# A change to a kernel

A Trainium2 kernel in raw Bass. Each change is traced through the code before it is run; then its result is given, and at the end why.

## The inputs

From the reference program:

~~~python
kernel_name = 'mk_cond_resid_d4_seqx_r4_aca9e0'
~~~

The reference program's inputs, by name, type and shape:

~~~text
x: float32 [64, 64, 512]
itok_B_1_198: int32 [64]
itok_B_0_7: int32 [64]
fside_8xS_0: float32 [8, 64]
L0_cond_weights: float32 [200, 64, 64]
L1_cond_weights: float32 [8, 64, 64]
L2_cond_weights: float32 [8, 64, 64]
L3_cond_Wg: float32 [512, 2048]
L3_cond_Wu: float32 [512, 2048]
L3_cond_Wd: float32 [2048, 512]
L3_cond_Ag: float32 [8, 512, 16]
L3_cond_Bg: float32 [8, 16, 2048]
L3_cond_Au: float32 [8, 512, 16]
L3_cond_Bu: float32 [8, 16, 2048]
L3_cond_Ad: float32 [8, 2048, 16]
L3_cond_Bd: float32 [8, 16, 512]
~~~

## The kernel

This version passes the check below. Parts that the changes do not touch are left out, as marked.

~~~python
from contextlib import ExitStack
import concourse.bass as bass
from concourse import mybir
F32 = mybir.dt.float32
F32R = mybir.dt.float32r
I32 = mybir.dt.int32
U32 = mybir.dt.uint32
ALU = mybir.AluOpType
ACT = mybir.ActivationFunctionType
P = 128
SAMPLES, C, T = 64, 64, 512
ADAPTERS, RANK = 8, 16
HIDDEN = 2048
KC = T // P
BLOCKS = HIDDEN // P
PAIRS = SAMPLES // 2
QUARTERS = 4
QP = PAIRS // QUARTERS
TP = QP // 2
TOK = TP * P
SUPER = BLOCKS // 2
UNITS = BLOCKS + 1
A11, S1, A12, S2, A22_T3, S3, A22 = range(7)
S4 = A22_T3
KH = 2 * TOK
# ... lines 26 to 35 stand in the diff
BDN_AT = 14
# ... lines 37 to 42 stand in the diff
            return ctx.enter_context(nc.sbuf_tensor(name, shape, dt))
        def bank(name):
            return ctx.enter_context(nc.psum_tensor(name, [P, 512], F32))
        def sem(name):
            return ctx.enter_context(nc.semaphore(name))
        xo_hi = sb("xo_hi", [P, 7, KH], F32R)
        xo_lo = sb("xo_lo", [P, 7, KH], F32R)
        acc = sb("acc", [P, 2, QP, T])
# ... lines 51 to 61 stand in the diff
        up0 = sb("up0", [P, TOK])
        up1 = sb("up1", [P, TOK])
        h_hi = sb("h_hi", [P, 2, 2, TOK], F32R)
        h_lo = sb("h_lo", [P, 2, 2, TOK], F32R)
        st_hi = sb("st_hi", [P, 4, WH])
        st_lo = sb("st_lo", [P, 7, WH])
# ... lines 68 to 91 left out
        px = bank("px")
        py = bank("py")
# ... lines 94 to 99 stand in the diff
            return ap.bitcast(F32)
        def part(ap):
            return ap.bitcast(F32R)
# ... lines 103 to 117 left out
        a2_raw = [acc[:, 1, i:i + 2, :].rearrange("p a n -> p (a n)") for i in (0, 6)]
        s_raw = {S1: acc[:, 1, 2:4, :].rearrange("p a n -> p (a n)"), S2: acc[:, 1, 4:6, :].rearrange("p a n -> p (a n)"),
                 S3: vacc[:, :, :].rearrange("p a n -> p (a n)"),
                 S4: wd_raw[:, :, :].rearrange("p a n -> p (a n)")[:, 0:KH]}
        layer_banks = pd + [px, py, pv, pz]
        turn_banks = [py, pv, py, pv]
# ... lines 124 to 131 stand in the diff
        consts = sem("consts")
        pool_step = sem("pool_step")
# ... lines 134 to 144 left out
        pick_made = sem("pick_made")
# ... lines 146 to 156 left out
        o_a2_kept = sem("o_a2_kept")
        o_s1_sum = sem("o_s1_sum")
# ... lines 159 to 166 stand in the diff
        turn_kept = sem("turn_kept")
        s1_summed = sem("s1_summed")
        s2_summed = sem("s2_summed")
        turn_summed = sem("turn_summed")
        turn_hi = sem("turn_hi")
        turn_lo_v = sem("turn_lo_v")
        turn_lo_p = sem("turn_lo_p")
# ... lines 174 to 179 left out
        layer_add = sem("layer_add")
        raw_in = sem("raw_in")
# ... lines 182 to 187 stand in the diff
        b_got_in = [sem(f"b_got_in{t}") for t in range(2)]
        p1_mm = sem("p1_mm")
        p5_mm = sem("p5_mm")
        p6_mm = sem("p6_mm")
        p2_mm = sem("p2_mm")
        p7_mm = sem("p7_mm")
        p3_mm = sem("p3_mm")
        lora22_mm = sem("lora22_mm")
        p4_mm = sem("p4_mm")
        s1_kept = sem("s1_kept")
        s5_kept = sem("s5_kept")
        s2_kept = sem("s2_kept")
        c11_done = sem("c11_done")
        u3_done = sem("u3_done")
        c12_done = sem("c12_done")
        c22_done = sem("c22_done")
        c21_kept = sem("c21_kept")
        silu0_done = sem("silu0_done")
        h_done = [sem(f"h_done{t}") for t in range(2)]
        h_hi_done = [sem(f"h_hi_done{t}") for t in range(2)]
        h_lo_done = [sem(f"h_lo_done{t}") for t in range(2)]
        down_half = sem("down_half")
        down_mm = sem("down_mm")
        down_add = sem("down_add")
        ua_hi_done = sem("ua_hi_done")
        ua_done = sem("ua_done")
# ... lines 214 to 224 left out
        def phase(q, m, t):
            return q * 2 * SUPER + 2 * m + t
        def blocks_done(q, b):
            return q * BLOCKS + b + 1
# ... lines 229 to 254 left out
        def parts_at(q, b):
            return turn_at(q, b - 1)
        def turns(q, j):
            return TP * q + j + 1
        def piece_at(q, b):
            return b + 2 if q == 0 and b + 2 < PIECES else None
        def piece(k):
            if k == 0:
                return slice(0, 4), slice(0, 2 * BW)
# ... lines 264 to 270 stand in the diff
            return [v[:, 0, :], v[:, 1, :]]
        def st_hi_of(lo):
            if lo == 0:
                return part(st_hi[:, :, :])
            return v[:, :, :].rearrange("p a n -> p (a n)")[:, 0:3 * WH].rearrange("p (k n) -> p k n", k=3)
        @block.sync
        def _(sp):
            def load_x(q, t):
                src = x[16 * q + 8 * t:16 * q + 8 * t + 8].rearrange("(q s) c t -> (s c) q t", s=2)
# ... lines 280 to 284 left out
            def next_weights(n):
                for g in range(4):
                    sp.wait_ge(w_done[g], n + 2)
                load_weights(n + 2)
# ... lines 289 to 302 stand in the diff
                sp.wait_ge(b_lo_done, k + 1)
                for g, st in enumerate((st_hi, st_lo)):
# ... lines 305 to 311 stand in the diff
                    sp.dma_start(xops[g, lo:hi, :, first:first + P].rearrange("k p n -> p k n"),
                                 st[:, :, c * P:(c + 1) * P]).then_inc(xops_out[lo // 4], 16)
            def store_last_pairs():
                q = QUARTERS - 1
                for p in range(TP, QP):
                    first = 2 * (QP * q + p)
# ... lines 318 to 320 left out
            def store_y(q, t):
                first = 16 * q + 8 * t
# ... lines 323 to 325 left out
            sp.dma_start(ints[:, 0, :], subject.partition_broadcast(P)).then_inc(ints_in, 16)
            sp.dma_start(w2_four, w2_rows.rearrange("p (j n) -> p j n", j=TP)).then_inc(e0_in, 16)
            sp.dma_start(w1_four, w1_pairs.rearrange("p (j n) -> p j n", j=TP)).then_inc(e0_in, 16)
# ... lines 329 to 339 stand in the diff
            for g in range(4):
                sp.wait_ge(w_done[g], 1)
# ... lines 342 to 348 stand in the diff
                n = unit(q, b)
                if b == 0 and q:
# ... lines 351 to 356 stand in the diff
                        load_b(k + 1)
                    store_b(k)
                if b == 2 and q + 1 < QUARTERS:
                    sp.wait_ge(p2_mm, n + 1)
# ... lines 361 to 364 left out
                if parts_at(q, b) is not None:
                    j = parts_at(q, b)
                    for done, (lo, hi) in ((turn_lo_v, (0, 4)), (turn_lo_p, (4, 7))):
                        sp.wait_ge(turn_hi, 2 * turns(q, j) - (hi == 4))
                        store_parts(0, j, lo, hi, st_hi_of(lo).bitcast(F32))
                        sp.wait_ge(done, turns(q, j))
                        store_parts(1, j, lo, hi, st_lo[:, lo:hi, :])
                if (q, b) == (0, BDN_AT - 1):
# ... lines 373 to 381 stand in the diff
                    for done, k in ((p1_mm, A11), (p5_mm, S1), (p6_mm, S2), (p2_mm, A12), (p7_mm, S3), (p3_mm, S4),
                                    (p4_mm, A22)):
# ... lines 384 to 401 stand in the diff
            chain = [0]
# ... lines 403 to 441 left out
            def down_low(n):
                gp.wait_ge(dn_hi_done, n + 1)
                low(wd_lo[:, n % 2, :], wd_raw[:, n % 2, :], wd_hi[:, n % 2, :]).then_inc(dn_done, 1)
            def h_low(q, b, t):
                gp.wait_ge(h_hi_done[t], blocks_done(q, b))
                low(h_lo[:, t, b % 2, :], (g1 if t else g0)[:, :], h_hi[:, t, b % 2, :]).then_inc(h_lo_done[t], 1)
            for q, b in units():
# ... lines 449 to 451 left out
                if (q, b) == (0, BDN_AT):
                    gp.wait_ge(bdn_hi_done, 1)
                    low(bdn_lo[:, :], st_lo[:, 0:2, :].rearrange("p k n -> p (k n)"), bdn_hi[:, :]
# ... lines 455 to 485 stand in the diff
            def copy(dst, src):
                return act.activation(dst, src, ACT.Copy)
# ... lines 488 to 501 stand in the diff
            act.dma_start(ints[:, 1, :], adapter.partition_broadcast(P)).then_inc(ints_in, 16)
# ... lines 503 to 523 left out
            def keep_s1(n):
                act.wait_ge(p1_mm, n + 1)
                copy(g0[:, :], px[:, :]).then_inc(s1_kept, 1)
            def keep_s5(n):
                act.wait_ge(p5_mm, n + 1)
                copy(up1[:, :], py[:, :]).then_inc(s5_kept, 1)
# ... lines 530 to 545 stand in the diff
                    act.wait_ge(bdown_mm, q * QP + TP * t)
                copy(v_parts(q, t)[0], vacc[:, t, :]).then_inc(v_hi_done, 1)
            def ua_high(q, t, m):
                src = ((g0, up0), (g1, up1))[t][m]
                if q:
                    act.wait_ge(down_mm, 5 * (phase(q - 1, SUPER - 1, t) + 1))
                if (t, m) == (0, 0):
                    act.wait_ge(c11_done, unit(q, -1) + 1)
                elif (t, m) == (0, 1):
                    act.wait_ge(c12_done, unit(q, -1) + 1)
                elif (t, m) == (1, 0):
                    act.wait_ge(c21_kept, unit(q, -1) + 1)
# ... lines 558 to 600 stand in the diff
                    act.wait_ge(turn_mm, turns(q, j))
                    if turns(q, j) > 1:
# ... lines 603 to 610 stand in the diff
                if piece_at(q, b) is not None:
                    b_high(piece_at(q, b))
                if (q, b) == (0, BDN_AT):
                    act.wait_ge(bdn_in, 16)
                    copy(bdn_hi[:, :], st_lo[:, 0:2, :].rearrange("p k n -> p (k n)")).then_inc(bdn_hi_done, 1)
                j = parts_at(q, b)
                if j is not None:
                    act.wait_ge(turn_summed, turns(q, j))
# ... lines 619 to 625 stand in the diff
                    act.activation(g0[:, :], g0[:, :], ACT.Silu).then_inc(silu0_done, 1)
                else:
                    ua_high(q, 0, 0)
                i = pair_at(q, b)
                if i is not None:
                    pair = PAIR_ORDER[i]
# ... lines 632 to 638 stand in the diff
                    if b < 2:
                        act.wait_ge(sel_mm, q * QP + TP)
                    else:
                        act.wait_ge(down_mm, 5 * (phase(q, b // 2 - 1, 0) + 1))
# ... lines 643 to 647 left out
                if b >= 0:
                    if b == 0:
                        act.wait_ge(ua_done, 4 * q + 4)
                    else:
                        act.wait_ge(h_lo_done[1], blocks_done(q, b - 1))
                    act.activation(g1[:, :], px[:, :], ACT.Silu).then_inc(c21_kept, 1)
                else:
# ... lines 655 to 661 stand in the diff
                    if b < 2:
                        act.wait_ge(sel_mm, (q + 1) * QP)
                    elif b % 2 == 0:
                        act.wait_ge(down_half, phase(q, b // 2 - 1, 1) + 1)
# ... lines 666 to 675 left out
        def _(dve):
# ... lines 677 to 717 left out
            def tables():
                link(dve.memset(pattern[:, :, :], 0.0))
                for part in range(2):
                    for term in (part, part + 2):
                        dve.tensor_scalar(pattern[:, part, term * RANK:(term + 1) * RANK], r_int2[:, :],
# ... lines 723 to 737 stand in the diff
                dve.tensor_tensor(to(3), raw_w(1), to(1), ALU.subtract).then_inc(t_done, 1)
            def weights_low(n, g):
                lo, hi = GROUPS[g]
                src = w_raw[:, :, g, :] if g < 3 else w_raw[:, 1:2, 3, :]
                dve.wait_ge(w_hi_done[g], n + 1)
                dve.tensor_tensor(wg_lo[:, lo:hi, :], src, wg_hi[:, lo:hi, :], ALU.subtract).then_inc(w_done[g], 1)
# ... lines 744 to 748 left out
            def o_combine(t):
                dve.wait_ge(of_mm, t + 1)
                dve.tensor_tensor(f_four[t], four((pv, py)[t][:, :]), eb_four[t], ALU.add).then_inc(of_add, 1)
# ... lines 752 to 759 stand in the diff
                for j in range(TP):
                    p = q * QP + TP * t + j
                    if p >= TP:
                        dve.wait_ge(sel_mm, p - TP + 1)
                    dve.tensor_tensor(
                        sel[:, j],
                        pattern[:, :, :].unsqueeze(2).to_broadcast([P, 2, 2, 4 * RANK]),
                        onehot[:, 2 * p:2 * p + 2].unsqueeze(1).unsqueeze(3).to_broadcast([P, 2, 2, 4 * RANK]),
                        ALU.mult).then_inc(sel_done, 1)
# ... lines 769 to 807 left out
            for j in range(TP):
                dve.wait_ge(o_a1_hi, j + 1)
                ins = dve.tensor_tensor(
                    xo_lo[:, A11:A12 + 1:2, :].rearrange("p k (c n) -> p k c n", c=2)[:, :, :, j * P:(j + 1) * P],
                    pd[j][:, :].rearrange("p (k c n) -> p k c n", k=2, c=2),
# ... lines 813 to 820 stand in the diff
            dve.wait_ge(o_s1_sum, 2)
            for j in range(TP):
                dve.tensor_tensor(of_pair(s_raw[S2], j), of_pair(s_raw[S1], j), chunks(pd[j][:, 0:WH]), ALU.subtract
                                  ).then_inc(o_s2_sum, 1)
            o_low(S1, s_raw[S1])
            dve.wait_ge(e_out, 2 * 16)
            for j in range(TP):
                dve.tensor_tensor(of_pair(s_raw[S3], j), chunks(pd[j][:, 0:WH]), of_pair(a2_raw[0], j), ALU.subtract
                                  ).then_inc(o_s3_sum, 1)
            o_low(S2, s_raw[S2])
            dve.wait_ge(o_s2_sum, TP)
            for j in range(TP):
# ... lines 833 to 840 stand in the diff
                dve.wait_ge(turn_kept, g)
                dve.tensor_tensor(a(S1), st_a21[:, :], a(A22), ALU.add).then_inc(s1_summed, 1)
                dve.tensor_tensor(a(S3), a(A11), st_a21[:, :], ALU.subtract)
                dve.wait_ge(s1_summed, g)
                dve.tensor_tensor(a(S2), a(S1), a(A11), ALU.subtract).then_inc(s2_summed, 1)
                dve.wait_ge(s2_summed, g)
                dve.tensor_tensor(a(S4), a(A12), a(S2), ALU.subtract).then_inc(turn_summed, 1)
            def token_low(q, j):
# ... lines 849 to 854 stand in the diff
                    dve.wait_ge(down_mm, 5 * d + r + 1)
# ... lines 856 to 868 left out
            def v_mask(q, t):
                first = 2 * (q * QP + TP * t)
# ... lines 871 to 875 left out
            def v_low(q, t):
                dve.wait_ge(v_hi_done, 2 * q + t + 1)
                hi, lo = v_parts(q, t)
                dve.tensor_tensor(lo, vacc[:, t, :], hi, ALU.subtract).then_inc(v_done, 1)
            def finish(q, t, pairs=range(TP)):
                for j in pairs:
                    dve.wait_ge(bdown_mm, q * QP + TP * t + j + 1)
                    dst = acc[:, q % 2, TP * t + j, :]
                    dve.tensor_tensor(dst, finish_bank(q, t, j)[:, :], dst, ALU.add).then_inc(y_add, 1)
            def ua_low(q, t, m, nth):
# ... lines 886 to 891 stand in the diff
                    dve.tensor_tensor(
                        u[:, m, t * TOK:(t + 1) * TOK].rearrange("p (j s c) -> p j s c", j=TP, s=2),
# ... lines 894 to 911 stand in the diff
                    e = made(q, i)
                    dve.wait_ge(e_mm, e)
                    if e > 1:
# ... lines 915 to 945 stand in the diff
                    dve.tensor_tensor(g0[:, :], g0[:, :], up0[:, :], ALU.mult).then_inc(h_done[0], 1)
# ... lines 947 to 970 stand in the diff
                    if last:
                        v_low(q, phase_at[2])
                if b == BLOCKS - 1 and q + 1 < QUARTERS:
# ... lines 974 to 979 left out
        def _(pe):
# ... lines 981 to 1002 left out
            def turn(par, t, j, psum):
                for c in range(KC):
# ... lines 1005 to 1022 stand in the diff
                        if half == 0 and j == 0 and layer:
                            pe.wait_ge(layer_add, layer)
                        if half == 0 and j in (1, 3) and turned:
# ... lines 1026 to 1032 left out
                        else:
                            ins = split_product(pd[j][:, :], [s[:, j * P:(j + 1) * P] for s in hs],
                                                [w[:, half, 0:T] for w in (wd_hi, wd_lo)],
                                                start=(half == 0), stop=(half == 1))
                        if half:
                            ins.then_inc(down_mm, 1)
# ... lines 1039 to 1045 stand in the diff
                        for part, ua in enumerate((h_hi, h_lo)):
                            ins = pe.matmul(psum[:, j * P:(j + 1) * P],
                                            sel[:, j, part].rearrange("p s e -> p (s e)"),
                                            ua[:, t, m, j * P:(j + 1) * P], start=(part == 0), stop=(part == 1))
                    ins.then_inc(sel_mm, 1)
            def finish(q, t):
                pe.wait_ge(v_done, 2 * q + t + 1)
                vs = v_parts(q, t)
                for j in range(TP):
                    cols = slice(j * P, (j + 1) * P)
                    if t and q + 1 < QUARTERS:
                        pe.wait_ge(y_add, q * QP + j + 1)
                    elif t:
                        pe.wait_ge(down_add, added(phase(q, SUPER - 1, 1), j))
                    elif q + 1 == QUARTERS and j == TP - 1:
                        pe.wait_ge(y_add, q * QP + 1)
                    for i, (vp, w) in enumerate(((vs[0], bdn_hi), (vs[0], bdn_lo), (vs[1], bdn_hi))):
                        ins = pe.matmul(finish_bank(q, t, j)[:, :], vp[:, cols], w[:, :], start=(i == 0), stop=(i == 2))
                    ins.then_inc(bdown_mm, 1)
# ... lines 1065 to 1113 left out
            for q, b in units():
# ... lines 1115 to 1118 left out
                first = n == 0
# ... lines 1120 to 1126 stand in the diff
                    pe.wait_ge(o_layer_a, TP + 1)
                if adapters:
                    tokens_ready(q, A11)
                product(px, A11, True, True).then_inc(p1_mm, 1)
# ... lines 1131 to 1147 left out
                if j is not None:
                    pe.wait_ge(layer_add, made(q, 2 * j + 1))
                    pe.wait_ge(down_add, 5 * phases_before(q, b))
                    turn((q + 1) % 2, 0, j, pd[1])
# ... lines 1152 to 1158 stand in the diff
                product(px, S2, False, True).then_inc(p6_mm, 1)
                if i is not None:
# ... lines 1161 to 1164 left out
                if not first:
# ... lines 1166 to 1172 left out
                    ins = product(pz, A12, True, True)
                    if not adapters:
                        pe.wait_ge(b_got_in[0], (q * SUPER + b // 2 + 1) * TP * 16)
# ... lines 1176 to 1182 stand in the diff
                product(px, S3, False, True).then_inc(p7_mm, 1)
                if i is not None:
# ... lines 1185 to 1199 left out
                ins.then_inc(p3_mm, 1)
                if not adapters:
                    pe.wait_ge(c11_done, n + 1)
# ... lines 1203 to 1209 stand in the diff
                ins = product(px, A22, False, True)
                if not adapters:
                    ins = lora(px, b, 0, 1)
# ... lines 1213 to 1287 left out
~~~

## The check

Each version is built for the chip and then run in the instruction-level simulator with its race detector on. The run must end, and the outputs must be finite and agree with the reference within bounds. A version can fail by a data race, a semaphore race, a deadlock, NaN or inf, wrong values, a read of memory that it has not written, or a refusal by the build. The simulator fills memory that was never written with NaN and refuses most reads of bytes that still belong to an earlier tile. The race detector takes semaphore waits and drains, with what follows from them, as order. Queue order serves between TensorE's matmuls and transposes, except in the row-tile case below; on another engine it does not order a compute instruction's write after an earlier compute instruction's read, whatever the distance. It also counts as data races, when nothing orders them, two engines on one PSUM bank and 32-partition quadrant, reads included; two matmuls from different row tiles of one tiling mode into one bank and quadrant; and two Pool instructions in which different Q7 cores both read or both write the same 16 partitions, the cores being counted from each operand's start partition. A wait on an engine's compute instruction covers its earlier compute instructions. Most reads of SBUF or PSUM bytes last written under another tensor's name are refused, padding included.

## Change 1, to the kernel above

~~~diff
--- before.py
+++ after.py
@@ -26,10 +26,12 @@
 WH = 2 * P
 DOWN_COLS = T + P
 GROUPS = ((0, 2), (2, 4), (4, 6), (6, 7))
+HIGH_ORDER = (S1, A22, S2, S3, S4)
+LOW_ORDER = (S1, S2, S3, S4, A22)
 PAIR_ORDER = (0, 4, 1, 5, 2, 6, 3, 7)
 PAIRS_FROM = 3
 TURNS_FROM = 5
-WARM_UP = (8, 1, 9, 4)
+WARM_UP = (14, 4, 9, 4)
 SUBJECTS = 200
 BW = 4 * P
 PIECES = SUPER - 1
@@ -37,6 +39,8 @@
 def cond_resid_kernel(nc, x, subject, adapter, w0_rows, w1_pairs, w2_rows, bias_pairs, w_gu, w_dn, b_rows, bd_rows, out):
     b_table = [nc.dram_tensor(f"b_table{m}", (2 * P, BW), F32).ap() for m in range(SUPER)]
     e_table = nc.dram_tensor("e_table", (2 * ADAPTERS * C, P), F32).ap()
+    wg_parts = nc.dram_tensor("wg_parts", (UNITS, P, 2, 7, WH), F32).ap()
+    wd_parts = nc.dram_tensor("wd_parts", (BLOCKS, P, 2, DOWN_COLS), F32).ap()
     xops = nc.dram_tensor("xops", (2, 7, P, KH), F32).ap()
     with ExitStack() as ctx:
         def sb(name, shape, dt=F32):
@@ -51,11 +55,9 @@
         u = sb("u", [P, 2, 2 * TOK], F32R)
         vacc = sb("vacc", [P, 2, TOK])
         w_raw = sb("w_raw", [P, 2, 4, WH])
-        wg_hi = sb("wg_hi", [P, 7, WH], F32R)
-        wg_lo = sb("wg_lo", [P, 7, WH], F32R)
+        wg = sb("wg", [P, 2, 7, WH], F32R)
         wd_raw = sb("wd_raw", [P, 2, DOWN_COLS])
-        wd_hi = sb("wd_hi", [P, 2, DOWN_COLS], F32R)
-        wd_lo = sb("wd_lo", [P, 2, DOWN_COLS], F32R)
+        wd = sb("wd", [P, 2, 2, DOWN_COLS], F32R)
         b_got = sb("b_got", [P, QP, BW], F32R)
         g0 = sb("g0", [P, TOK])
         g1 = sb("g1", [P, TOK])
@@ -94,6 +96,8 @@
         pz = bank("pz")
         pd = [bank(f"pd{i}") for i in range(4)]
         pv = bank("pv")
+        wg_hi, wg_lo = wg[:, 0], wg[:, 1]
+        wd_hi, wd_lo = wd[:, :, 0], wd[:, :, 1]
         def four(ap):
             return ap.rearrange("p (j n) -> p j n", j=TP)
         def raw(ap):
@@ -124,8 +128,8 @@
         ints_in = sem("ints_in")
         bias_in = sem("bias_in")
         e0_in = sem("e0_in")
-        b_in = [sem(f"b_in{i}") for i in range(PIECES)]
-        b_out = [sem(f"b_out{i}") for i in range(PIECES)]
+        b_in = [sem(f"b_in{i}") for i in range(2)]
+        b_out = [sem(f"b_out{i}") for i in range(2)]
         bdn_in = sem("bdn_in")
         e_out = sem("e_out")
         oe_in = [sem(f"oe_in{i}") for i in range(2)]
@@ -159,8 +163,8 @@
         o_s2_sum = sem("o_s2_sum")
         o_s3_sum = sem("o_s3_sum")
         o_s4_sum = sem("o_s4_sum")
-        o_hi = [sem(f"o_hi{k}") for k in range(7)]
-        o_done = [sem(f"o_done{k}") for k in range(7)]
+        o_hi = sem("o_hi")
+        o_done = sem("o_done")
         x_in = [[sem(f"x_in{p}{t}") for t in range(2)] for p in range(2)]
         y_out = [[sem(f"y_out{p}{t}") for t in range(2)] for p in range(2)]
         turn_mm = sem("turn_mm")
@@ -182,6 +186,10 @@
         t_done = sem("t_done")
         w_hi_done = [sem(f"w_hi_done{g}") for g in range(4)]
         w_done = [sem(f"w_done{g}") for g in range(4)]
+        w_out = [sem(f"w_out{g}") for g in range(4)]
+        w_in = [sem(f"w_in{g}") for g in range(4)]
+        dn_out = [sem(f"dn_out{i}") for i in range(2)]
+        parts_in = [sem(f"parts_in{i}") for i in range(2)]
         dn_in = [sem(f"dn_in{i}") for i in range(2)]
         dn_hi_done = sem("dn_hi_done")
         dn_done = sem("dn_done")
@@ -264,7 +272,9 @@
             first = 2 * (k % 2)
             return slice(first, first + 2), slice((k + 1) * BW, (k + 2) * BW)
         def piece_out(k):
-            return (4 if k == 0 else 2) * 16
+            return 16 * sum(4 if i == 0 else 2 for i in range(k % 2, k + 1, 2))
+        def splits(n):
+            return n + 1 < UNITS
         def v_parts(q, t):
             if q + 1 == QUARTERS:
                 return [u[:, g, t * TOK:(t + 1) * TOK] for g in range(2)]
@@ -289,14 +299,35 @@
             def load_down(n):
                 if n >= 2:
                     sp.wait_ge(dn_done, n - 1)
-                sp.dma_start(wd_raw[:, n % 2, :], w_dn[n % BLOCKS]).then_inc(dn_in[n % 2], 16)
+                sp.dma_start(wd_raw[:, n % 2, :], w_dn[n]).then_inc(dn_in[n % 2], 16)
+            def store_weights(n, g):
+                lo, hi = GROUPS[g]
+                sp.wait_ge(w_done[g], n + 1)
+                sp.dma_start(wg_parts[n, :, :, lo:hi, :], raw(wg[:, :, lo:hi, :])).then_inc(w_out[g], 16)
+            def load_parts(n, g):
+                lo, hi = GROUPS[g]
+                sp.wait_ge((p5_mm, p2_mm, p3_mm, p4_mm)[g], n)
+                sp.dma_start(raw(wg[:, :, lo:hi, :]), wg_parts[n % UNITS, :, :, lo:hi, :]).then_inc(w_in[g], 16)
+            def store_down(b):
+                sp.wait_ge(dn_done, b + 1)
+                sp.dma_start(wd_parts[b], raw(wd[:, b % 2])).then_inc(dn_out[b % 2], 16)
+            def load_down_parts(q, b):
+                d = phase(q, b // 2, 0) - 1
+                for half in range(2):
+                    if q == 1 and b == 0:
+                        sp.wait_ge(dn_out[half], SUPER * 16)
+                    if half:
+                        sp.wait_ge(down_mm, 5 * (d + 1))
+                    else:
+                        sp.wait_ge(down_half, d + 1)
+                    sp.dma_start(raw(wd[:, half]), wd_parts[b + half]).then_inc(parts_in[half], 16)
             def load_b(k):
                 slots, cols = piece(k)
                 for before in range(k):
                     if set(range(7)[piece(before)[0]]) & set(range(7)[slots]):
-                        sp.wait_ge(b_out[before], piece_out(before))
+                        sp.wait_ge(b_out[before % 2], piece_out(before))
                 sp.dma_start(st_lo[:, slots, :].rearrange("p g n -> p (g n)"), b_rows[:, cols]
-                             ).then_inc(b_in[k], 16)
+                             ).then_inc(b_in[k % 2], 16)
             def store_b(k):
                 slots, cols = piece(k)
                 sp.wait_ge(b_hi_done, k + 1)
@@ -305,7 +336,7 @@
                     for m in range(cols.start // BW, cols.stop // BW):
                         first = slots.start + (2 * m if k == 0 else 0)
                         sp.dma_start(b_table[m][g * P:(g + 1) * P, :],
-                                     st[:, first:first + 2, :].rearrange("p g n -> p (g n)")).then_inc(b_out[k], 16)
+                                     st[:, first:first + 2, :].rearrange("p g n -> p (g n)")).then_inc(b_out[k % 2], 16)
             def store_parts(g, j, lo, hi, st):
                 for c in range(2):
                     first = c * TOK + j * P
@@ -329,11 +360,10 @@
             sp.wait_ge(ints_in, 2 * 16)
             sp.wait_ge(e0_in, 2 * 16)
             load_weights(0)
-            sp.wait_ge(pick_made, TP)
             load_x(0, 0)
             load_x(0, 1)
+            load_b(0)
             sp.wait_ge(oe_add, 1)
-            load_b(0)
             for s in range(2):
                 sp.dma_start(e_table[s * ADAPTERS * C:(s + 1) * ADAPTERS * C].rearrange("(j p) n -> p j n", p=P),
                              es_four[:, :, (1 - s) * C:(1 - s) * C + P]).then_inc(e_out, 16)
@@ -342,7 +372,9 @@
             load_weights(1)
             store_b(0)
             load_b(1)
-            sp.wait_ge(o_done[S4], 1)
+            for g in range(4):
+                store_weights(0, g)
+            sp.wait_ge(o_done, LOW_ORDER.index(S4) + 1)
             load_down(0)
             load_down(1)
             for q, b in units():
@@ -351,6 +383,11 @@
                     store_y(q - 1, 0)
                 if b == 1 and q:
                     store_y(q - 1, 1)
+                if q and b % 2 and b > 0:
+                    load_down_parts(q, b - 1)
+                parts = not splits(n) and n + 1 < QUARTERS * UNITS
+                if parts and b < BLOCKS - 1:
+                    load_parts(n + 1, 0)
                 k = piece_at(q, b)
                 if k is not None:
                     if k + 1 < PIECES:
@@ -373,9 +410,12 @@
                     for half in range(2):
                         sp.wait_ge(xops_out[half], TP * 64)
                     sp.dma_start(st_lo[:, 0:2, :].rearrange("p k n -> p (k n)"), bd_rows).then_inc(bdn_in, 16)
-                if b >= 1 and b % 2 and b + 1 < BLOCKS:
-                    load_down(blocks_done(q, b))
-                    load_down(blocks_done(q, b) + 1)
+                if q == 0 and b >= 1 and b % 2:
+                    store_down(b - 1)
+                    store_down(b)
+                    if b + 1 < BLOCKS:
+                        load_down(b + 1)
+                        load_down(b + 2)
                 if b == BLOCKS - 1 and q + 1 < QUARTERS:
                     for half in range(2):
                         sp.wait_ge(xops_out[half], TP * (q + 1) * 64)
@@ -384,18 +424,26 @@
                         sp.wait_ge(done, n + 1)
                         for g, xo in enumerate((xo_hi, xo_lo)):
                             sp.dma_start(raw(xo[:, k, :]), xops[g, k]).then_inc(xop_in[k], 16)
-                    next_weights(n)
-                    load_down(blocks_done(q, b))
-                    load_down(blocks_done(q, b) + 1)
-                elif n + 2 < QUARTERS * UNITS:
-                    next_weights(n)
+                        if k in (S1, A12, S4, A22):
+                            g = (S1, A12, S4, A22).index(k)
+                            if q == 0:
+                                sp.wait_ge(w_out[g], UNITS * 16)
+                            load_parts(n + 1, g)
+                elif parts:
+                    for g in range(1, 4):
+                        load_parts(n + 1, g)
+                elif splits(n):
+                    for g in range(4):
+                        store_weights(n + 1, g)
+                    if n + 2 < UNITS:
+                        next_weights(n)
             store_y(QUARTERS - 1, 0)
             store_last_pairs()
             for t in range(2):
                 for half in range(2):
                     sp.wait_ge(y_out[half][t], (1 + TP if t and half == (QUARTERS - 1) % 2 else 2) * 16)
-            for k in range(PIECES):
-                sp.wait_ge(b_out[k], piece_out(k))
+            for k in range(PIECES - 2, PIECES):
+                sp.wait_ge(b_out[k % 2], piece_out(k))
             sp.wait_ge(e_out, 2 * 16)
         @block.gpsimd
         def _(gp):
@@ -455,31 +503,33 @@
                         ).then_inc(bdn_done, 1)
                 if b == -1:
                     continue
-                if b % 2:
-                    down_low(blocks_done(q, b - 2))
-                    down_low(blocks_done(q, b - 1))
+                if b % 2 and q == 0:
+                    down_low(b - 1)
+                    down_low(b)
                 i = pair_at(q, b + 1)
                 if i is not None:
                     gather_pair(q, i)
                 gathers = b % 2 and (q, b) != (QUARTERS - 1, BLOCKS - 1)
                 m, to_q = ((b + 1) // 2, q) if b + 1 < BLOCKS else (0, q + 1)
                 if gathers:
-                    gp.wait_ge(b_out[max(0, m - 1)], piece_out(max(0, m - 1)))
+                    k = max(0, m - 1)
+                    gp.wait_ge(b_out[k % 2], piece_out(k))
                     gp.wait_ge(p3_mm, n + 1)
                     gather_b(to_q, m, 0, range(0, 2))
-                h_low(q, b, 0)
+                if q == 0:
+                    h_low(q, b, 0)
                 j = parts_at(q, b)
-                if j is not None:
+                if j is not None and q == 0:
                     gp.wait_ge(turn_hi, 2 * turns(q, j))
                     low(part(st_lo[:, 4:7, :]), st_lo[:, 4:7, :], st_hi_of(4)).then_inc(turn_lo_p, 1)
                 if gathers:
                     gather_b(to_q, m, 0, range(2, TP))
-                if b == BLOCKS - 1:
+                if b == BLOCKS - 1 and q == 0:
                     h_low(q, b, 1)
                 if gathers:
                     gp.wait_ge(p4_mm, n + 1)
                     gather_b(to_q, m, 1)
-                if b < BLOCKS - 1:
+                if b < BLOCKS - 1 and q == 0:
                     h_low(q, b, 1)
         @block.scalar
         def _(act):
@@ -488,14 +538,18 @@
             def weights_high(n, g):
                 lo, hi = GROUPS[g]
                 act.wait_ge(t_done, 4 * n + (1, 3, 2, 4)[g])
+                if n:
+                    act.wait_ge(w_out[g], n * 16)
                 src = w_raw[:, :, g, :] if g < 3 else w_raw[:, 1:2, 3, :]
                 copy(wg_hi[:, lo:hi, :], src).then_inc(w_hi_done[g], 1)
             def down_high(n):
                 act.wait_ge(dn_in[n % 2], (n // 2 + 1) * 16)
+                if n >= 2:
+                    act.wait_ge(dn_out[n % 2], n // 2 * 16)
                 copy(wd_hi[:, n % 2, :], wd_raw[:, n % 2, :]).then_inc(dn_hi_done, 1)
             def b_high(k):
                 slots, _ = piece(k)
-                act.wait_ge(b_in[k], 16)
+                act.wait_ge(b_in[k % 2], (k // 2 + 1) * 16)
                 copy(part(st_hi[:, slots, :]), st_lo[:, slots, :]).then_inc(b_hi_done, 1)
             def add_bias(dst, psum, pair):
                 return act.activation(dst, psum, ACT.Identity, bias=bias[:, pair:pair + 1])
@@ -530,16 +584,9 @@
             def keep_s2(n):
                 act.wait_ge(p6_mm, n + 1)
                 copy(up0[:, :], px[:, :]).then_inc(s2_kept, 1)
-            for k, summed in ((S1, o_s1_sum), (S2, o_s2_sum), (S3, o_s3_sum), (S4, o_s4_sum)):
+            def sum_high(k, summed):
                 act.wait_ge(summed, 2 if k == S1 else TP)
-                copy(xo_hi[:, k, :], s_raw[k]).then_inc(o_hi[k], 1)
-                if k == S1:
-                    keep_s1(0)
-                    copy(xo_hi[:, A22, :], a2_raw[1]).then_inc(o_hi[A22], 1)
-                if k == S2:
-                    keep_s5(0)
-                if k == S3:
-                    keep_s2(0)
+                copy(xo_hi[:, k, :], s_raw[k]).then_inc(o_hi, 1)
             def v_high(q, t):
                 act.wait_ge(v_masked, 2 * q + t + 1)
                 if q + 1 < QUARTERS:
@@ -558,43 +605,56 @@
                 else:
                     act.wait_ge(u3_done, unit(q, -1) + 1)
                 copy(h_hi[:, t, m, :], src[:, :]).then_inc(ua_hi_done, 1)
-            def down_highs(q, b):
-                B = q * BLOCKS + b - 1
-                d = phase(q, b // 2 - 1, 1) if b > 1 else phase(q - 1, SUPER - 1, 1)
-                if d >= 0:
-                    act.wait_ge(down_half, d + 1)
-                down_high(B)
-                if d >= 0:
-                    act.wait_ge(down_mm, 5 * (d + 1))
-                down_high(B + 1)
+            sum_high(S1, o_s1_sum)
+            keep_s1(0)
+            copy(xo_hi[:, A22, :], a2_raw[1]).then_inc(o_hi, 1)
+            sum_high(S2, o_s2_sum)
+            keep_s5(0)
+            sum_high(S3, o_s3_sum)
+            weights_high(1, 0)
+            sum_high(S4, o_s4_sum)
+            keep_s2(0)
+            ua_high(0, 0, 0)
+            act.wait_ge(p2_mm, 1)
+            weights_high(1, 1)
+            ua_high(0, 1, 1)
+            ua_high(0, 0, 1)
+            weights_high(1, 2)
+            act.wait_ge(p4_mm, 1)
+            copy(g1[:, :], px[:, :]).then_inc(c21_kept, 1)
+            ua_high(0, 1, 0)
+            weights_high(1, 3)
             for q, b in units():
                 n = unit(q, b)
-                last = n + 1 == QUARTERS * UNITS
-                if b % 2 and b > 1:
-                    down_highs(q, b)
+                if n == 0:
+                    continue
+                if b % 2 and b > 1 and q == 0:
+                    d = phase(q, b // 2 - 1, 1)
+                    act.wait_ge(down_half, d + 1)
+                    down_high(b - 1)
+                    act.wait_ge(down_mm, 5 * (d + 1))
+                    down_high(b)
                 if b == -1 and q:
                     v_high(q - 1, 0)
                 if b == 0:
                     act.wait_ge(ua_done, 4 * q + 2)
-                elif n:
+                else:
                     act.wait_ge(h_lo_done[0], blocks_done(q, b - 1))
-                if n:
-                    keep_s1(n)
+                keep_s1(n)
                 if b == 0:
                     act.wait_ge(ua_done, 4 * q + 4)
-                elif n:
+                else:
                     act.wait_ge(h_done[1], blocks_done(q, b - 1))
-                if n:
-                    keep_s5(n)
-                if not last and b > 1:
+                keep_s5(n)
+                if splits(n) and b > 1:
                     weights_high(n + 1, 0)
-                if b != 0 and n:
+                if b != 0:
                     act.wait_ge(h_done[0], blocks_done(q, b - 1))
-                if n:
-                    keep_s2(n)
-                if b == 1:
-                    down_highs(q, b)
-                if not last and b <= 1:
+                keep_s2(n)
+                if (q, b) == (0, 1):
+                    down_high(0)
+                    down_high(1)
+                if splits(n) and b <= 1:
                     weights_high(n + 1, 0)
                 j = turn_at(q, b)
                 if j is not None:
@@ -603,8 +663,8 @@
                         for half in range(2):
                             act.wait_ge(xops_out[half], (turns(q, j) - 1) * 64)
                     if (q, j) == (0, 0):
-                        for k in range(PIECES):
-                            act.wait_ge(b_out[k], piece_out(k))
+                        for k in range(PIECES - 2, PIECES):
+                            act.wait_ge(b_out[k % 2], piece_out(k))
                     copy(st_lo[:, A11:A12 + 1:2, :], pd[1][:, :].rearrange("p (k n) -> p k n", k=2))
                     copy(st_a21[:, :], pd[3][:, 0:WH])
                     copy(st_lo[:, A22, :], pd[3][:, WH:2 * WH]).then_inc(turn_kept, 1)
@@ -619,7 +679,7 @@
                     copy(st_hi_of(0), st_lo[:, 0:4, :]).then_inc(turn_hi, 1)
                     copy(st_hi_of(4), st_lo[:, 4:7, :]).then_inc(turn_hi, 1)
                 act.wait_ge(p2_mm, n + 1)
-                if not last:
+                if splits(n):
                     weights_high(n + 1, 1)
                 if b >= 0:
                     act.wait_ge(c11_done, n + 1)
@@ -632,7 +692,7 @@
                     act.wait_ge(layer_mm, made(q, i))
                     add_bias(acc[:, (q + 1) % 2, pair, :], pd[0][:, :], (q + 1) * QP + pair).then_inc(layer_add, 1)
                 act.wait_ge(p3_mm, n + 1)
-                if not last:
+                if splits(n):
                     weights_high(n + 1, 2)
                 if b >= 0:
                     act.wait_ge(h_done[0], blocks_done(q, b))
@@ -655,7 +715,7 @@
                     if q:
                         act.wait_ge(h_lo_done[1], blocks_done(q, -1))
                     copy(g1[:, :], px[:, :]).then_inc(c21_kept, 1)
-                if not last:
+                if splits(n):
                     weights_high(n + 1, 3)
                 if b >= 0:
                     act.wait_ge(h_done[1], blocks_done(q, b))
@@ -723,15 +783,10 @@
                                           0.0, None, ALU.is_equal)
                 link(dve.tensor_scalar(onehot[:, :], adf[:, :], p_f[:, 0:1], None, ALU.is_equal))
             def sums(n):
-                first_sums(n)
-                second_sums(n)
-            def first_sums(n):
                 raw_w, to = (lambda g: w_raw[:, 0, g, :]), (lambda g: w_raw[:, 1, g, :])
                 dve.wait_ge(raw_in, (n + 1) * 16)
                 dve.tensor_tensor(to(0), raw_w(3), raw_w(0), ALU.subtract).then_inc(t_done, 1)
                 dve.tensor_tensor(to(2), raw_w(2), raw_w(3), ALU.subtract).then_inc(t_done, 1)
-            def second_sums(n):
-                raw_w, to = (lambda g: w_raw[:, 0, g, :]), (lambda g: w_raw[:, 1, g, :])
                 dve.wait_ge(t_done, 4 * n + 1)
                 dve.tensor_tensor(to(1), raw_w(2), to(0), ALU.subtract).then_inc(t_done, 1)
                 dve.wait_ge(t_done, 4 * n + 3)
@@ -752,8 +807,8 @@
             def of_pair(ap, j):
                 return ap.rearrange("p (c n) -> p c n", c=2)[:, :, j * P:(j + 1) * P]
             def o_low(k, src):
-                dve.wait_ge(o_hi[k], 1)
-                dve.tensor_tensor(xo_lo[:, k, :], src, xo_hi[:, k, :], ALU.subtract).then_inc(o_done[k], 1)
+                dve.wait_ge(o_hi, HIGH_ORDER.index(k) + 1)
+                dve.tensor_tensor(xo_lo[:, k, :], src, xo_hi[:, k, :], ALU.subtract).then_inc(o_done, 1)
             def chunks(ap):
                 return ap.rearrange("p (c n) -> p c n", c=2)
             def selectors(q, t):
@@ -813,8 +868,10 @@
                     xo_hi[:, A11:A12 + 1:2, :].rearrange("p k (c n) -> p k c n", c=2)[:, :, :, j * P:(j + 1) * P],
                     ALU.subtract)
             ins.then_inc(o_a1_done, 1)
-            selectors(0, 0)
+            sums(1)
             for i in range(2):
+                if i:
+                    selectors(0, 0)
                 both = [a.rearrange("p (c n) -> p c n", c=2)[:, :, 2 * i * P:2 * (i + 1) * P] for a in (s_raw[S1], *a2_raw)]
                 dve.wait_ge(o_a2_kept, 2 * (i + 1))
                 dve.tensor_tensor(both[0], both[1], both[2], ALU.add).then_inc(o_s1_sum, 1)
@@ -833,8 +890,6 @@
                 dve.tensor_tensor(of_pair(s_raw[S4], j), chunks(pd[j][:, WH:2 * WH]), of_pair(s_raw[S2], j), ALU.subtract
                                   ).then_inc(o_s4_sum, 1)
             o_low(S3, s_raw[S3])
-            o_low(S4, s_raw[S4])
-            o_low(A22, a2_raw[1])
             def token_sums(q, j):
                 a = lambda k: st_lo[:, k, :]
                 g = turns(q, j)
@@ -849,6 +904,10 @@
                 dve.wait_ge(turn_hi, 2 * turns(q, j) - 1)
                 dve.tensor_tensor(part(st_lo[:, 0:4, :]), st_lo[:, 0:4, :], st_hi_of(0), ALU.subtract
                                   ).then_inc(turn_lo_v, 1)
+                if q:
+                    dve.wait_ge(turn_hi, 2 * turns(q, j))
+                    dve.tensor_tensor(part(st_lo[:, 4:7, :]), st_lo[:, 4:7, :], st_hi_of(4), ALU.subtract
+                                      ).then_inc(turn_lo_p, 1)
             def add_down(q, m, t):
                 d = phase(q, m, t)
                 for r, j in enumerate(order(d)):
@@ -886,6 +945,22 @@
                 src = ((g0, up0), (g1, up1))[t][m]
                 dve.wait_ge(ua_hi_done, 4 * q + nth)
                 dve.tensor_tensor(h_lo[:, t, m, :], src[:, :], h_hi[:, t, m, :], ALU.subtract).then_inc(ua_done, 1)
+            def c11(n):
+                dve.wait_ge(p2_mm, n + 1)
+                dve.wait_ge(s1_kept, n + 1)
+                dve.tensor_tensor(g0[:, :], pz[:, :], g0[:, :], ALU.add).then_inc(c11_done, 1)
+            def u3(n):
+                dve.wait_ge(p7_mm, n + 1)
+                dve.wait_ge(s5_kept, n + 1)
+                dve.tensor_tensor(up1[:, :], px[:, :], up1[:, :], ALU.add).then_inc(u3_done, 1)
+            def c12(n):
+                dve.wait_ge(p3_mm, n + 1)
+                dve.wait_ge(s2_kept, n + 1)
+                dve.tensor_tensor(up0[:, :], py[:, :], up0[:, :], ALU.add).then_inc(c12_done, 1)
+            def h_low(q, b, t):
+                dve.wait_ge(h_hi_done[t], blocks_done(q, b))
+                dve.tensor_tensor(h_lo[:, t, b % 2, :], (g1 if t else g0)[:, :], h_hi[:, t, b % 2, :], ALU.subtract
+                                  ).then_inc(h_lo_done[t], 1)
             def select(q, t):
                 dve.wait_ge(sel_mm, q * QP + TP * (t + 1))
                 for m, psum in enumerate(((py, pz), (pd[0], pd[1]))[t]):
@@ -894,18 +969,35 @@
                         psum[:, :].rearrange("p (j s c) -> p j s c", j=TP, s=2),
                         half_mask[:, :].unsqueeze(1).unsqueeze(3).to_broadcast([P, TP, 2, C]),
                         ALU.mult).then_inc(u_done, 1)
+            c11(0)
+            o_low(S4, s_raw[S4])
+            o_low(A22, a2_raw[1])
+            ua_low(0, 0, 0, 1)
+            u3(0)
+            weights_low(1, 0)
+            c12(0)
+            weights_low(1, 1)
+            ua_low(0, 1, 1, 2)
+            ua_low(0, 0, 1, 3)
+            weights_low(1, 2)
+            ua_low(0, 1, 0, 4)
+            select(0, 0)
+            weights_low(1, 3)
+            selectors(0, 1)
             for q, b in units():
                 n = unit(q, b)
                 last = n + 1 == QUARTERS * UNITS
-                if not last and b > 0:
+                if n == 0:
+                    continue
+                if splits(n) and b > 0:
                     sums(n + 1)
                 if parts_at(q, b) is not None:
                     token_sums(q, parts_at(q, b))
-                if b == -1 and q:
+                if b == -1:
                     v_low(q - 1, 0)
                 if b == 0 and q:
                     v_low(q - 1, 1)
-                if not last and b > 0:
+                if splits(n) and b > 0:
                     weights_low(n + 1, 0)
                 i = pair_at(q, b)
                 if i is not None:
@@ -915,31 +1007,24 @@
                         dve.wait_ge(layer_mm, e - 1)
                     dve.tensor_tensor(f_one[:, :], pd[2][:, 0:P], eb_one[:, i % 2, :], ALU.add
                                       ).then_inc(f_done, 1)
-                dve.wait_ge(p2_mm, n + 1)
-                dve.wait_ge(s1_kept, n + 1)
-                dve.tensor_tensor(g0[:, :], pz[:, :], g0[:, :], ALU.add).then_inc(c11_done, 1)
-                if not last and b <= 0:
-                    first_sums(n + 1)
-                behind = b <= 0 or parts_at(q, b) is not None
-                if not last and not behind:
+                c11(n)
+                behind = b == 0 or parts_at(q, b) is not None
+                if splits(n) and b == 0:
+                    sums(n + 1)
+                if splits(n) and not behind:
                     weights_low(n + 1, 1)
-                dve.wait_ge(p7_mm, n + 1)
-                dve.wait_ge(s5_kept, n + 1)
-                dve.tensor_tensor(up1[:, :], px[:, :], up1[:, :], ALU.add).then_inc(u3_done, 1)
-                if not last and b <= 0:
-                    second_sums(n + 1)
+                u3(n)
                 if b == -1:
                     ua_low(q, 0, 0, 1)
                 if b == 0:
                     select(q, 1)
-                if not last and b <= 0:
+                if splits(n) and b == 0:
                     weights_low(n + 1, 0)
-                if not last and behind and b:
+                if splits(n) and behind:
                     weights_low(n + 1, 1)
                 if parts_at(q, b) is not None:
                     token_low(q, parts_at(q, b))
-                dve.wait_ge(p3_mm, n + 1)
-                dve.tensor_tensor(up0[:, :], py[:, :], up0[:, :], ALU.add).then_inc(c12_done, 1)
+                c12(n)
                 if b >= 0:
                     dve.wait_ge(silu0_done, blocks_done(q, b))
                     dve.wait_ge(c12_done, n + 1)
@@ -947,24 +1032,23 @@
                     dve.wait_ge(lora22_mm, blocks_done(q, b))
                     dve.wait_ge(u3_done, n + 1)
                     dve.tensor_tensor(up1[:, :], pz[:, :], up1[:, :], ALU.add).then_inc(c22_done, 1)
-                    if b == 0:
-                        weights_low(n + 1, 1)
-                    if not last:
+                    if splits(n):
                         weights_low(n + 1, 2)
+                    if q:
+                        h_low(q, b, 0)
                     dve.wait_ge(c21_kept, n + 1)
                     dve.wait_ge(c22_done, blocks_done(q, b))
                     dve.tensor_tensor(g1[:, :], g1[:, :], up1[:, :], ALU.mult).then_inc(h_done[1], 1)
-                    if not last:
+                    if splits(n):
                         weights_low(n + 1, 3)
+                    if q:
+                        h_low(q, b, 1)
                 else:
                     ua_low(q, 0, 1, 2)
                     ua_low(q, 1, 1, 3)
-                    weights_low(n + 1, 2)
                     ua_low(q, 1, 0, 4)
                     select(q, 0)
-                    if q:
-                        finish(q - 1, 0)
-                    weights_low(n + 1, 3)
+                    finish(q - 1, 0)
                     selectors(q, 1)
                 for phase_at in down_phases(q, b):
                     add_down(*phase_at)
@@ -1005,18 +1089,26 @@
                     ins = pe.transpose(psum[:, c * P:(c + 1) * P], acc[:, par, TP * t + j, c * P:(c + 1) * P],
                                        ident[:, :])
                 return ins
+            def weights_ready(n, g):
+                if n < UNITS:
+                    pe.wait_ge(w_done[g], n + 1)
+                else:
+                    pe.wait_ge(w_in[g], (n - UNITS + 1) * 16)
             def tokens_ready(q, k):
                 if q:
                     pe.wait_ge(xop_in[k], q * 2 * 16)
                 elif k in (A11, A12):
                     pe.wait_ge(o_a1_done, 1)
                 else:
-                    pe.wait_ge(o_done[k], 1)
+                    pe.wait_ge(o_done, LOW_ORDER.index(k) + 1)
             def down(q, m, t, layer=0, turned=0, finished=0):
                 d = phase(q, m, t)
                 for half in range(2):
                     pe.wait_ge(h_lo_done[t], q * BLOCKS + 2 * m + half + 1)
-                    pe.wait_ge(dn_done, q * BLOCKS + 2 * m + half + 1)
+                    if q == 0:
+                        pe.wait_ge(dn_done, 2 * m + half + 1)
+                    else:
+                        pe.wait_ge(parts_in[half], ((q - 1) * SUPER + m + 1) * 16)
                     for r, j in enumerate(order(d)):
                         if half == 0 and d:
                             pe.wait_ge(down_add, added(d - 1, j))
@@ -1039,7 +1131,7 @@
                         elif r == 4:
                             ins.then_inc(down_half, 1)
             def select(q, t):
-                pe.wait_ge(ua_done, 4 * q + 2 * (t + 1))
+                pe.wait_ge(ua_done, 4 * q + 2 * (t + 1) if q else 3 + t)
                 for j in range(TP):
                     pe.wait_ge(sel_done, q * QP + TP * t + j + 1)
                     for m, psum in enumerate(((py, pz), (pd[0], pd[1]))[t]):
@@ -1120,7 +1212,7 @@
                 if first:
                     for a in range(2):
                         first_turn(a)
-                pe.wait_ge(w_done[0], n + 1)
+                weights_ready(n, 0)
                 if n:
                     pe.wait_ge(c21_kept, n)
                 else:
@@ -1152,7 +1244,7 @@
                     turn((q + 1) % 2, 1, j, pd[3]).then_inc(turn_mm, 1)
                 if first:
                     warm_up(WARM_UP[3], pv)
-                pe.wait_ge(w_done[1], n + 1)
+                weights_ready(n, 1)
                 pe.wait_ge(s1_kept, n + 1)
                 if adapters:
                     tokens_ready(q, S2)
@@ -1176,7 +1268,7 @@
                         pe.wait_ge(u_done, 4 * q + 2)
                         ins = lora(pz, b, 0, 0)
                     ins.then_inc(p2_mm, 1)
-                pe.wait_ge(w_done[2], n + 1)
+                weights_ready(n, 2)
                 pe.wait_ge(s2_kept, n + 1)
                 if adapters:
                     tokens_ready(q, S3)
@@ -1203,7 +1295,7 @@
                     pe.wait_ge(b_got_in[1], (q * SUPER + b // 2 + 1) * TP * 16)
                     pe.wait_ge(u_done, 4 * q + 4)
                     lora(pz, b, 1, 1, start=True).then_inc(lora22_mm, 1)
-                pe.wait_ge(w_done[3], n + 1)
+                weights_ready(n, 3)
                 pe.wait_ge(u3_done, n + 1)
                 if adapters:
                     tokens_ready(q, A22)
~~~

### Trace

1. Hunks in order.
 - Constants: `HIGH_ORDER`, `LOW_ORDER`, `WARM_UP`; DRAM tables `wg_parts`, `wd_parts`.
 - `wg_hi`/`wg_lo` and `wd_hi`/`wd_lo` become views of `wg` and `wd`.
 - `b_in`, `b_out` shrink to two semaphores by parity; `o_hi`, `o_done` to one each; `w_out`, `w_in`, `dn_out`, `parts_in` are new.
 - `piece_out` becomes cumulative; `splits(n)` is added.
 - SP: stores and reloads of weight parts; `load_b(0)` moves up; a `pick_made` wait goes.
 - Pool: `down_low`, `h_low` and the turn low part run only in q 0.
 - ACT: unit 0 is unrolled in front of the loop, and the loop skips n == 0.
 - DVE: the same unrolling; `h_low` and the second turn part for q > 0.
 - PE: `weights_ready`, `parts_in`, a new `ua_done` count in `select`.

2. Views. `wg` is [P, 2, 7, WH], the same bytes as two [P, 7, WH] tensors. `wd` is [P, 2, 2, DOWN_COLS], and `wd[:, :, 0]` indexed `[:, n % 2, :]` is a [P, DOWN_COLS] row. SBUF does not grow. `raw(wg[:, :, lo:hi, :])` is P x 2 x (hi-lo) x WH, the shape of `wg_parts[n, :, :, lo:hi, :]`. Partitions stay in dim 0.

3. `o_hi` and `o_done`. ACT increments in the order S1, A22, S2, S3, S4, which is `HIGH_ORDER`. DVE runs `o_low` for S1, S2, S3, then S4, A22, which is `LOW_ORDER`. One engine increments each, so `o_done >= 4` for S4 covers it. Closed.

4. Merged `b_out`. Can piece 2's increments fill a wait meant for piece 0? `piece_out(0)` = 64 and `piece_out(2)` = 96. The Trainium skill on DMA warns that two DMAs in flight on one semaphore can satisfy an early wait. `store_b(2)` comes after `load_b(2)`, whose slots 0:2 overlap piece 0's 0:4, so SP has already waited `b_out[0] >= 64`. On `b_in[0]`, `load_b(2)` follows the same wait, hence follows piece 0's load. Closed for these.

5. `w_out`. Before the loop SP runs `store_weights(0, g)`, needing `w_done[g] >= 1`. ACT's `weights_high(1, g)` waits `w_out[g] >= 16` before overwriting, so the second store cannot be in flight with the first. Closed.

6. Does the unrolled start reach its end? SP issues `load_weights(1)`, `store_b(0)`, `load_b(1)`, the four stores, then waits `o_done >= 4`. ACT: S1, keep_s1, A22, S2, keep_s5, S3, `weights_high(1, 0)` (`t_done >= 5`, from DVE `sums(1)`), S4. DVE: `c11(0)` needs `p2_mm` 1 and `s1_kept` 1, then `o_low(S4)`. PE's p2 product precedes p7 and needs no S4. No cycle in the printed lines.

7. `ua` order. ACT does (0,0), (1,1), (0,1), (1,0), with DVE the same under counts 1 to 4. PE's `select(0, 0)` needs both m of t 0, complete at 3, and the wait is `3 + t` = 3. For t 1 it is 4. Closed.

8. What did unit 0 of the ACT loop do that the unrolled block must repeat? The new loop begins `if n == 0: continue`. The old body at (0, -1) had the S1/S5/S2 guards, p2, the ua highs, c21 and the four `weights_high`. It also held, at loop-body indentation, `if piece_at(q, b) is not None: b_high(piece_at(q, b))`. With `return b + 2 if q == 0 and b + 2 < PIECES else None` and PIECES = 7, `piece_at(0, -1)` = 1. So the old unit 0 ran `b_high(1)`. The unrolled block, printed in full from `sum_high(S1, o_s1_sum)` to `weights_high(1, 3)`, has no `b_high`.

9. Could a left-out line supply it? ACT lines 503 to 523 must hold `b_high(0)`, since `store_b(0)` waits `b_hi_done >= 1` before the loop. They are unchanged, and the passing version ran `b_high(1)` from the loop, so a second copy there would have broken its counts. Piece 1 is therefore never split: `b_hi_done` is 1 when ACT enters the loop.

10. SP at n = 0: `piece_at(0, -1)` = 1, so `load_b(2)` runs after `b_out[0] >= 64`, then `store_b(1)` executes `sp.wait_ge(b_hi_done, 2)`. The next increment can come only from `b_high(2)`, in ACT's unit 1 (q 0, b 0).

11. Does ACT reach `b_high(2)`? Unit 1 order: `ua_done >= 2`, `keep_s1(1)`, `ua_done >= 4`, `keep_s5(1)`, `keep_s2(1)`, then `if splits(n) and b <= 1: weights_high(n + 1, 0)`, that is `weights_high(2, 0)`, with `act.wait_ge(t_done, 4 * 2 + 1)` = 9. `b_high` stands below it. After `sums(0)` and `sums(1)`, `t_done` is 8.

12. Who raises `t_done` to 9? DVE `sums(2)` in unit 1, after `c11(1)`, waits `raw_in >= 48`. The third load is `load_weights(2)`, issued by `next_weights(0)` at the end of SP's unit 0 under `elif splits(n)`. That lies below `store_b(1)` in SP's stream. The cycle: SP waits for `b_hi_done` 2 from ACT; ACT waits for `t_done` 9 from DVE; DVE waits for `raw_in` 48 from SP. Nothing outside the cycle increments these.

13. Could it be averted by ACT's order? A `b_high(2)` ahead of `weights_high(2, 0)` would satisfy the wait with the wrong piece and store unsplit `st_hi` slots. The printed order puts it after, so the stop comes first.

14. DVE's own skip of n == 0 loses nothing comparable: c11, u3, c12, the four ua lows, select, selectors and weights_low 0 to 3 are all repeated, and sums(1) moved ahead. `parts_at` and `pair_at` start at later blocks.

15. Part reloads in q >= 1: `load_parts(n+1, 0)` waits `p5_mm >= n`; the deciding waits for later reuse lie well past the stop. The early `load_b(0)` and the removed `pick_made` wait touch `st_lo` and `acc` against aliases in left-out lines, which cannot be judged here.

16. Weighing. The lost `b_high(1)` is certain on every schedule and closes a three-engine cycle in units 0 and 1, ahead of any output. The unjudged early loads are only possible faults. The forecast is a hang.

Verdict before the run: it deadlocks (chance of passing: 4 in 100).

### Result

The version deadlocked.

~~~text
DeadlockException: Deadlock detected!
simulate(): machine quiescent with 24 timeline(s) still parked — deadlock:
  core 0 I-1221: parked on SemWait { wait: SyncWait { sync_type: semaphore, id: 117, ant_name: Some("b_hi_done"), wait_mode: sem_ge_imm, wait_value: Some(2), wait_reg: None }, receive_overhead_ns: 35 }
  core 0 I-2439: parked on SemWait { wait: SyncWait { sync_type: semaphore, id: 175, ant_name: Some("t_done"), wait_mode: sem_ge_imm, wait_value: Some(9), wait_reg: None }, receive_overhead_ns: 4 }
  core 0 I-4523: parked on SemWait { wait: SyncWait { sync_type: semaphore, id: 174, ant_name: Some("raw_in"), wait_mode: sem_ge_imm, wait_value: Some(48), wait_reg: None }, receive_overhead_ns: 7 }
[cut]
~~~

## Trying a fix

Steps 8 to 12 found this fault. The three printed waits, `b_hi_done` 2, `t_done` 9 and `raw_in` 48, are step 12's cycle; the message is cut after them. The repair must give the unrolled ACT block `b_high(1)`, before the loop's `b_high(2)`.

~~~diff
--- before.py
+++ after.py
@@ -625,4 +625,5 @@
             ua_high(0, 1, 0)
             weights_high(1, 3)
+            b_high(1)
             for q, b in units():
                 n = unit(q, b)
~~~

`b_high(1)` waits for `b_in[1]` 16, from `load_b(1)`, which SP issues ahead of the stores that `weights_high(1, 3)` already awaits, so no new cycle arises. That load also follows `b_out[0]` 64, so the overwritten `st_hi` slots are free. The counts then run on: `store_b(1)`, `load_weights(2)`, `sums(2)`. The main risk is a fault that the stop hid: early `load_b(0)` against left-out aliases, or the part reloads from q 1. A pass is likelier than not. Chance of passing: 72 in 100.

The patched version passed the check.

The pass confirms that the absent `b_high(1)` was the fault and that this kernel meets no second one in the check; the patched version was not run on a chip. It cures the fault, adds no semaphore wait beyond the call's own, and keeps the whole change.

## Why change 1 failed

Program order decides the case: a wait that stands above the instruction on which its own count depends, through other engines, can never be met. Before the change, the loop's own call of `b_high(piece_at(q, b))` in unit 0 protected these lines, since it stood ahead of the next unit's `weights_high`. A chip would hang too (not run): the waits are in the program, and the Trainium skill on debugging hangs lists unsatisfiable semaphore waits as a cause.

The trace in hindsight. Step 8 decided it by setting the skipped loop body against the unrolled block, and steps 10 to 12 closed the ring.

Step 8 is false in saying that the old body at (0, -1) "had the S1/S5/S2 guards": those stood under `elif n:` (the S2 guard under `if b != 0 and n:`) and the calls under `if n:`, so at n == 0 they did nothing. `keep_s1(0)`, `keep_s5(0)` and `keep_s2(0)` ran before the loop.

Step 15 is false in "`load_parts(n+1, 0)` waits `p5_mm >= n`": the wait uses the function's own argument, so the value is n + 1.

Step 9 inferred `b_high(0)` from left-out lines; the stop at a wait for 2 fits it. Step 14 placed `parts_at` and `pair_at` by left-out lines. Step 15 left the early `load_b(0)` and the removed `pick_made` wait open. The deadlock alone does not settle them; the pass of the patched version, which leaves both in place, does so for the checker only.

To carry over. When a loop's first trip is unrolled and skipped, list every call the old body made on that trip, conditional helpers such as `b_high(piece_at(q, b))` included, and check that each has a copy or is no longer needed, and that the semaphore counts still meet the other engines' waits.
